# A change to a kernel

A Trainium2 kernel in raw Bass. Each change is traced through the code before it is run; then its result is given, and at the end why.

## The inputs

From the reference program:

~~~python
kernel_name = 'mk_xattn_ffn_d4_seqx_r4_4eba3b'
~~~

The reference program's inputs, by name, type and shape:

~~~text
x: float32 [4, 1024, 256]
ctx_1024: float32 [4, 77, 256]
mask_BxS2_if0: int32 [4, 77]
mask_BxS2_ik0: int32 [4, 77]
L0_xattn_Wq: float32 [256, 256]
L0_xattn_Wk: float32 [128, 256]
L0_xattn_Wv: float32 [256, 256]
L0_xattn_Wo: float32 [256, 256]
L0_xattn_lambda_q1: float32 [128]
L0_xattn_lambda_k1: float32 [128]
L0_xattn_lambda_q2: float32 [128]
L0_xattn_lambda_k2: float32 [128]
L0_ffn_ln1_g: float32 [256]
L0_ffn_ln1_b: float32 [256]
L0_ffn_ln2_g: float32 [256]
L0_ffn_ln2_b: float32 [256]
L0_ffn_Wq: float32 [256, 256]
L0_ffn_bq: float32 [256]
L0_ffn_Wk: float32 [256, 256]
L0_ffn_bk: float32 [256]
L0_ffn_Wv: float32 [256, 256]
L0_ffn_bv: float32 [256]
L0_ffn_Wp: float32 [256, 256]
L0_ffn_bp: float32 [256]
L0_ffn_gate_W: float32 [256, 8]
L0_ffn_gate_b: float32 [8]
L0_ffn_exp_W1: float32 [8, 256, 1024]
L0_ffn_exp_b1: float32 [8, 1024]
L0_ffn_exp_W2: float32 [8, 1024, 256]
L0_ffn_exp_b2: float32 [8, 256]
L1_xattn_Wq: float32 [256, 256]
L1_xattn_Wk: float32 [256, 256]
L1_xattn_Wv: float32 [256, 256]
L1_xattn_Wo: float32 [256, 256]
L1_xattn_bo: float32 [256]
L1_ffn_W1: float32 [1024, 256]
L1_ffn_b1: float32 [1024]
L1_ffn_W2: float32 [256, 1024]
L1_ffn_b2: float32 [256]
L2_xattn_Wq: float32 [256, 256]
L2_xattn_bq: float32 [256]
L2_xattn_Wk: float32 [256, 256]
L2_xattn_bk: float32 [256]
L2_xattn_Wv: float32 [256, 256]
L2_xattn_bv: float32 [256]
L2_xattn_Wo: float32 [256, 256]
L2_xattn_bo: float32 [256]
L2_ffn_W_exp: float32 [256, 1024]
L2_ffn_b_exp: float32 [1024]
L2_ffn_up_weights: float32 [10, 512, 2, 2]
L2_ffn_up_bias: float32 [1024]
L2_ffn_down_weights: float32 [10, 512, 2, 2]
L2_ffn_W_con: float32 [1024, 256]
L2_ffn_b_con: float32 [256]
L2_ffn_down_bias: float32 [256]
L3_xattn_q_w: float32 [256, 256]
L3_xattn_q_b: float32 [256]
L3_xattn_k_w: float32 [256, 256]
L3_xattn_k_b: float32 [256]
L3_xattn_v_w: float32 [256, 256]
L3_xattn_v_b: float32 [256]
L3_ffn_Wq: float32 [256, 1024]
L3_ffn_bq: float32 [1024]
L3_ffn_Wk: float32 [256, 1024]
L3_ffn_bk: float32 [1024]
L3_ffn_Wv: float32 [256, 1024]
L3_ffn_bv: float32 [1024]
L3_ffn_Wr: float32 [256, 16]
L3_ffn_br: float32 [16]
L3_ffn_Wo: float32 [256, 256]
L3_ffn_bo: float32 [256]
~~~

## The kernel

This version passes the check below. Parts that the changes do not touch are left out, as marked.

~~~python
from contextlib import ExitStack
import concourse.bass as bass
from concourse import mybir
import numpy as np
P = 128
NB, T, D, TC = 4, 1024, 256, 77
NT = T // P
KD = D // P
CH = 512
HID = 4 * D
NM = HID // P
NE = 8
# ... lines 13 to 19 stand in the diff
EPS = 1e-5
LAM0 = 0.8 - 0.6 * float(np.exp(-0.3 * 12))
WS = 64.0
BIG = 60000.0
# ... lines 24 to 26 left out
NP = 5
TCH = CH // P
LAG = 4.0
# ... lines 30 to 34 left out
F32, F16, I32, U32 = mybir.dt.float32, mybir.dt.float16, mybir.dt.int32, mybir.dt.uint32
ALU, ACT, AX = mybir.AluOpType, mybir.ActivationFunctionType, mybir.AxisListType.X
FLAT = ["A0q", "A0o", "B0q", "B0k", "B0v", "C1q", "D2q", "E3q", "C1o", "D2o"]
PADDED = ["B0p", "F3o"]
CTXW = ["A0k", "A0v", "C1k", "C1v", "D2k", "D2v", "E3k", "E3v"]
BROW = ["B0v", "B0p", "C1o", "D2v", "D2o", "E3v", "F3o", "L2con", "L2down"] + [f"e{e}" for e in range(NE)]
# ... lines 41 to 43 left out
NBC = BC_E1 + NE * NM
LOW, HIGH = 7, 3
XL = ["C1", "D2", "E3"]
PADDED_KEYS = ["C1", "D2"]
FLAT_N, PAD_N = KD * D, GH * D
N_LOADS = 13
UP_RING, DOWN_RING = 5, 3
class Ledger:
    def __init__(self, known):
        self.count, self.value, self.slot, self.freed = {}, {}, {}, {}
        self.known = known
# ... lines 55 to 67 left out
def own_attention_steps(route):
    order = [(t, j) for pair in ((0, 7), (1, 6), (2, 5), (3, 4)) for j in range(GH) for t in pair]
    spread = [4, 6, 6, 6, 5, 5, 0, 0]
    steps = [("S", 0, t, j) for t in range(NT) for j in range(GH)] + [("MT", 0)]
    for g in range(NG):
        ahead = [("S", g + 1) + o for o in order] if g + 1 < NG else []
        for kt in range(NT):
# ... lines 75 to 91 left out
def chunk_steps(c):
    steps, now = [], [LAG * c]
# ... lines 94 to 105 left out
        add(1.5 if L in PADDED_KEYS else 2.0, "Q", L, c, 1)
        add(0.0 if L in PADDED_KEYS else 1.0, "LD", L, c, 0)
        add(0.0 if L in PADDED_KEYS else 4.0, "LD", L, c, 1)
# ... lines 109 to 127 left out
        for kind, t, at in (("H1", 0, 0.0), ("H1", 1, 1.4), ("QZ", 0, 2.8), ("H1", 2, 5.0), ("QZ", 1, 6.4), ("HR", 0, 6.4), ("HQ", 0, 7.4), ("H1", 3, 8.6),
                            ("H2", 0, 8.8), ("QZ", 2, 10.0), ("HR", 1, 10.0), ("HQ", 1, 11.0), ("H2", 1, 12.4), ("QZ", 3, 13.6), ("HR", 2, 13.6),
                            ("HQ", 2, 14.6), ("H2", 2, 16.0), ("HR", 3, 17.2), ("HQ", 3, 18.2), ("H2", 3, 19.6)):
# ... lines 131 to 146 left out
    return steps
def chain_steps():
    return [step for at, step in sorted(chunk_steps(0) + chunk_steps(1), key=lambda s: s[0])]
def last_attention_steps():
    steps = [("S", 0, t, c) for t in range(NT) for c in range(2)] + [("MT", 0)]
# ... lines 152 to 171 stand in the diff
        def sb(name, shape, dt):
            return ctx.enter_context(nc.sbuf_tensor(name, shape, dt))
# ... lines 174 to 176 left out
        Wp = sb("weights_padded", [P, len(PADDED), 2, GH, D], F16)
# ... lines 178 to 180 left out
        RT = sb("butterflied_W_con_turned", [P, NM, D], F32)
        X = sb("x_tokens", [P, NT, D], F32)
        H = sb("h_tokens", [P, NT, D], F32)
# ... lines 184 to 192 left out
        ident = sb("ident", [P, P], F16)
        big = sb("big_ident", [P, P], F16)
# ... lines 195 to 201 stand in the diff
        upb = sb("up_bias_whole", [P, NM], F32)
        gateW = sb("gate_W", [P, 2, KD, NE], F16)
        gateb = sb("gate_b", [P, NE], F32)
        iota = sb("iota", [P, NE], F32)
# ... lines 206 to 228 left out
        gcol = sb("gates_by_row", [P, 8], F32)
        arena = sb("arena", [P, 16 * 1024], F32)
        def area(kb, n, dt=F32, rows=P):
            v = arena[0:rows, int(kb * 256):int(kb * 256) + (n if dt == F32 else n // 2)]
            return v if dt == F32 else v.bitcast(dt)
# ... lines 234 to 244 left out
        tmp = area(60, T)
# ... lines 246 to 250 left out
        ON = area(44, 2 * NG * T, F16).rearrange("p (s g c) -> p s g c", s=2, g=NG)
# ... lines 252 to 306 left out
        pi = {n: i for i, n in enumerate(PADDED)}
# ... lines 308 to 322 left out
        xq = [area(32 * c + 24, TCH * D, F16).rearrange("p (t d) -> p t d", d=D) for c in range(2)]
# ... lines 324 to 337 stand in the diff
        q_mats = QS[:, :, :, :].rearrange("p b h c -> p (b h c)").bitcast(F32).rearrange("p (n m c) -> p n m c", m=NM, c=P)
# ... lines 339 to 376 left out
        def did(name, *key):
            inc = 16 if name[:3] in ("ld_", "st_") else 1
            return sems[name], led.mark(name, key, inc)
        def of(name, *key, batch=None):
            return sems[name], led.at(name, key, batch)
        def slot(*key):
            return SLOT[led.slot[led.full(key)]]
        def released(key, name, by):
            led.freed[led.full(key)] = (name, led.full(by))
# ... lines 386 to 403 left out
        def _(sp):
# ... lines 405 to 420 left out
            sp.wait_ge(once["mixed_up"], 2 * NM)
# ... lines 422 to 428 stand in the diff
                             (F3Wr[:], A["F3_Wr"]), (F3br[:], A["F3_br"])]:
# ... lines 430 to 461 left out
            sp.wait_ge(once["first"], 32)
# ... lines 463 to 474 left out
            def stacks(L, own, g):
                buf = g % 3
                if g >= 3:
                    sp.wait_ge(*of("pe", L, "ST", g - 3, NT - 1 if own else 0, GH - 1))
# ... lines 479 to 495 left out
            def sums(L, ot, g, rows):
                n = len(range(*rows.indices(P)))
                w = n * T // P
                sp.wait_ge(*of("act", L, "ot", g, 1))
                sp.dma_start(rsum[:, g, 0:w], ot[rows, :].rearrange("j (a b) -> j a b", b=w)).then_inc(*did(f"ld_s{g}", L))
                sp.wait_ge(*of("dve", L, "rinv", g))
                sp.dma_start(ot[rows, :].rearrange("j (a b) -> j a b", b=w), rinv[:, g, 0:w]).then_inc(*did(f"ld_r{g}", L))
# ... lines 503 to 545 left out
            for b in range(NB):
# ... lines 547 to 570 left out
                if b + 1 == NB:
                    sp.wait_ge(*of("pe", "B0", "PV", NG - 1, NT - 1, 1))
# ... lines 573 to 576 left out
                if b + 1 < NB:
                    sp.wait_ge(*of("pe", "B0", "PV", NG - 1, NT - 1, 1))
# ... lines 579 to 641 left out
            with sp.Fori(0, NB) as b:
# ... lines 643 to 650 left out
                sp.wait_ge(*of("pe", "E3", "PV", 1, NG - 1))
# ... lines 652 to 657 left out
                for m in range(KD):
                    spill("F3", m)
                    for n, (dst, src) in enumerate([(QS[0:DS, 0], d_q[0]), (QS[DS:P, 0], d_q[1]), (KS[0:DS, 0], d_k[0]),
                                                    (KS[DS:P, 0], d_k[0]), (QS[0:DS, 1], d_q[0]), (KS[0:DS, 1], d_k[1])]):
                        sp.dma_start(dst[:, 2 * m:2 * m + 2], src[m * P:(m + 1) * P].rearrange("(h i) c -> i h c", i=DS)
                                     ).then_inc(*did(f"ld_stack{m}", "F3", n))
                max_rows("F3", 0)
                sp.wait_ge(*of("dve", "KP", "D2"))
                load_whole_keys(d_kx[1:][bs].rearrange("o s n p c -> (o s) n p c"))
# ... lines 667 to 673 stand in the diff
                    sp.dma_start(result[:, 2 * p:2 * p + 2], X[:, 2 * p:2 * p + 2]).then_inc(*did("st_out", p))
                sp.wait_ge(*of("dve", "final"))
                phase_end()
        @block.tensor
        def _(pe):
            holder, turn = {}, {"A": 0, "S": 0, "SB": 0}
            def claim(kind, *key):
                name = kind
                if kind in turn:
                    ring = ("S0", "S1", "B0", "B1") if kind == "SB" else (kind + "0", kind + "1")
                    name = ring[turn[kind] % len(ring)]
                    turn[kind] += 1
                led.slot[led.full(key)] = name
                if name in holder:
                    reader = led.known.freed[holder[name]] if known else None
                    pe.wait_ge(sems[reader[0] if known else "act"], led.known.value[reader] if known else 1)
                holder[name] = led.full(key)
                return SLOT[name]
# ... lines 692 to 694 left out
            def split3(o, left, right, first, last, **kw):
                pe.matmul(o, left[0], right[0], start=first, stop=False, **kw)
                pe.matmul(o, left[0], right[1], start=False, stop=False, **kw)
                return pe.matmul(o, left[1], right[0], start=False, stop=last, **kw)
            def bias_rows(o, name, n, idt=None, last=True, **kw):
                row = (ident if idt is None else idt)[:, bi[name]:bi[name] + 1].to_broadcast([P, n])
                pe.matmul(o, row, BR[:, 0], start=False, stop=False, **kw)
                return pe.matmul(o, row, BR[:, 1], start=False, stop=last, **kw)
            def parts(t, *i):
                return t[(slice(None), 0) + i], t[(slice(None), 1) + i]
# ... lines 705 to 725 left out
            pe.matmul(PS[:, UP_RING - 1, 0:2], onesf[:], wsc[:, 0:2], start=True, stop=True).then_inc(once["pe"], 1)
# ... lines 727 to 757 left out
            def expert_places(b):
# ... lines 759 to 762 left out
                pe.matmul(s[:, NT * NE:2 * NT * NE], onesf[:], chosen, start=True, stop=True).then_inc(*did("pe", "RT", "places"))
                led.batch = now
            banks = [None] * (NT // 2)
            def output_part(L, kind, g, on, w, bias):
                if kind == "WS":
                    pe.wait_ge(*of("dve", L, "onlo", g))
                for p, name in enumerate(("S0", "S1", "B0", "B1")):
                    if (p >= 2) != (kind == "WB"):
                        continue
                    if g == 0:
                        banks[p] = claim(name, L, "W", p)
                    for i in range(2):
                        o = banks[p][:, i * D:(i + 1) * D]
                        t = 2 * p + i
                        split3(o, parts(on, g, slice(t * P, (t + 1) * P)), (w[0:on.shape[0], 0, g, :], w[0:on.shape[0], 1, g, :]),
                               g == 0 and i == 0, False, skip_group_check=True)
                        if bias and g == 0:
                            bias_rows(o, bias, P, last=False, skip_group_check=True)
            def output_last(L, g, on, w):
                pe.wait_ge(*of("dve", L, "onlo", g))
                for t in range(NT):
                    mm = split3(banks[t // 2][:, (t % 2) * D:(t % 2 + 1) * D], parts(on, g, slice(t * P, (t + 1) * P)),
# ... lines 785 to 790 stand in the diff
                    project(N, (L, "k", m), wflat(L + "k", m))
                for t in range(NT):
                    s = claim("S", L, "v", t)
                    for k in range(KD):
                        split3(s[:, 0:D], parts(XT, k, slice(t * P, (t + 1) * P)),
                               (Wf[:, wi[L + "v"], 0, k, :], Wf[:, wi[L + "v"], 1, k, :]), k == 0, False)
                    bias_rows(s[:, 0:D], L + "v", P).then_inc(*did("pe", L, "v", t))
                steps = own_attention_steps(led.batch > 0)
                ring = {s[1:]: n % NP for n, s in enumerate(s for s in steps if s[0] == "ST")}
                for step in steps:
# ... lines 801 to 826 left out
                    elif kind == "ST":
# ... lines 828 to 842 left out
                        mm.then_inc(*did("pe", L, "ST", g, kt, j))
                    elif kind == "PV":
                        kt, c = step[2:]
                        if kt == 0 and c == 0:
                            acc = [claim("B0", L, "PVacc", g, 0), claim("B1", L, "PVacc", g, 1)]
                            if g == 0:
                                pe.wait_ge(*of("act", L, "vp", NT - 1))
                        if c == 0 or kt >= NT // 2:
                            pe.wait_ge(*of("act", L, "exp", g, kt, GH - 1))
                        a = max(kt * P, c * CH)
                        final = kt == NT // 2 * (c + 1) - 1
                        for j in range(GH):
                            v = VP[:, kt, g * GH + j, :]
                            p = PR[:, ring[g, kt, j], a:(c + 1) * CH]
                            mm = pe.matmul(acc[c][QUARTER * j:QUARTER * (j + 1), a - c * CH:CH], v, p, start=kt == 0, stop=final,
                                           tile_position=(0, QUARTER * j))
                        mm.then_inc(*did("pe", L, "PV", g, kt, c))
                    elif kind == "NB":
                        s = claim("A", L, "NB", g)
                        pe.wait_ge(*of(f"ld_r{g}", L))
# ... lines 863 to 1096 left out
            def experts():
# ... lines 1098 to 1128 left out
                acc = [None]
# ... lines 1130 to 1153 left out
            with pe.Fori(0, NB):
# ... lines 1155 to 1166 left out
                pe.matmul(s[:, 0:HS], onesf[0:1, :], rt[0:1, 48:48 + HS], start=True, stop=True).then_inc(*did("pe", "F", "G"))
# ... lines 1168 to 1187 left out
                for step in last_attention_steps():
# ... lines 1189 to 1203 left out
                    elif kind == "ST":
# ... lines 1205 to 1209 left out
                        for c in range(2):
                            pe.matmul(s[:, c * CH:(c + 1) * CH], KS[:, 0, h, kt * P:(kt + 1) * P], QS[:, 0, h, c * CH:(c + 1) * CH],
                                      start=True, stop=False)
                            mm = pe.matmul(s[:, c * CH:(c + 1) * CH], KS[0:MROW + 2, 1, h, kt * P:(kt + 1) * P],
# ... lines 1214 to 1238 stand in the diff
            def ctx_hi(w):
                if w >= 4:
                    act.wait_ge(once["ctx_lo"], w - 3)
                act.activation(ctx_split[:, w, 0], stage_ctx[:, w], ACT.Copy, scale=WS).then_inc(once["ctx_hi"], 1)
            for i in range(LOW):
                for m in range(NM):
                    n = i * NM + m
                    act.wait_ge(once["mixed_up"], n + 1)
                    act.activation(rows_e[:, m], PS[:, n % UP_RING, 0:D + 1], ACT.Copy).then_inc(once["put_up"], 1)
# ... lines 1248 to 1252 left out
            for i in range(LOW):
                for g in range(NM // 2):
                    n = i * (NM // 2) + g
                    act.wait_ge(once["mixed_down"], n + 1)
                    act.activation(rows_c[:, 2 * g:2 * g + 2], PS[:, UP_RING + n % DOWN_RING, :].rearrange("p (m d) -> p m d", d=D), ACT.Copy).then_inc(once["put_down"], 1)
                if i < 5:
                    act.activation(Wf[:, 2 * i:2 * i + 2, 0].rearrange("p w k d -> p w (k d)"),
                                   stage_flat[:, 2 * i * FLAT_N:2 * (i + 1) * FLAT_N].rearrange("p (w n) -> p w n", n=FLAT_N), ACT.Copy, scale=WS).then_inc(once["flat_hi"], 1)
                if i == 5:
                    act.wait_ge(once["weights_pad"], 16)
                    act.activation(Wp[:, :, 0].rearrange("p w k d -> p w (k d)"), stage_pad.rearrange("p (w n) -> p w n", n=PAD_N),
                                   ACT.Copy, scale=WS).then_inc(once["pad_hi"], 1)
# ... lines 1265 to 1272 left out
            def x_hi(N):
                for c in range(2):
                    act.wait_ge(*of("pe", "T", N, c))
                    act.activation(XT[:, 0, :, c * CH:(c + 1) * CH], both(slot("T", N, c)), ACT.Copy).then_inc(*did("act", N, "xhi", c))
# ... lines 1277 to 1295 left out
            def expert_hi(i, w):
# ... lines 1297 to 1299 left out
                elif led.batch:
                    act.wait_ge(*of("pe", "B0", "ST", NG - 1, NT - 1, GH - 1, batch=led.batch - 1))
                act.activation(w_split[:, w, 0], w_f32[:, w], ACT.Copy, scale=WS).then_inc(*did("act", "whi", i, w))
            def second_share(b):
                now, led.batch = led.batch, b
                act.wait_ge(*of("dve", "RT", "gap"))
                act.activation(gexp, gap, ACT.Exp).then_inc(*did("act", "RT", "exp"))
                led.batch = now
            def exps(L, steps):
                n = 0
                for step in steps:
                    if step[0] == "ST":
                        _, g, kt, j = step
                        act.wait_ge(*of("pe", L, "ST", g, kt, j))
                        if n >= NP:
                            g0, k0, j0 = [s[1:] for s in steps if s[0] == "ST"][n - NP]
                            act.wait_ge(*of("pe", L, "PV", g0, k0, 1))
                        act.activation(PR[:, n % NP, kt * P:T], slot(L, "ST", g, kt, j)[:, kt * P:T],
                                       ACT.Exp).then_inc(*did("act", L, "exp", g, kt, j))
# ... lines 1319 to 1322 left out
                    elif step[0] == "PV" and step[2:] == (NT - 1, 1):
                        g = step[1]
                        act.wait_ge(*of("pe", L, "PV", g, step[2], 1))
                        if g >= 2:
                            act.wait_ge(*of("dve", L, "onf", g - 2))
                        for c in range(2):
                            act.activation(OT[g][:, c * CH:(c + 1) * CH], slot(L, "PVacc", g, c), ACT.Copy).then_inc(*did("act", L, "ot", g, c))
                            released((L, "PVacc", g, c), "act", (L, "ot", g, c))
            def own_attention(L):
                q_k_f32(L)
                act.wait_ge(*of("dve", L, "ones"))
# ... lines 1334 to 1339 left out
            def context_keys():
                act.wait_ge(*of("ld_kvw", "context", NB - 1))
                act.activation(cts[:, 0], ct4, ACT.Copy).then_inc(*did("act", "cts_hi"))
# ... lines 1343 to 1353 left out
            def chain_step(kind, N, c, *i):
# ... lines 1355 to 1405 left out
                elif kind == "HQ":
# ... lines 1407 to 1410 left out
                    act.activation(hqT[c][:, t % 2], slot("L1", "HQ", c, t).bitcast(F16)[:, 0:HID], ACT.Copy).then_inc(*did("act", "L1", "hqT", c, t))
# ... lines 1412 to 1417 left out
            def difference_attention():
                act.activation(CT[:, 0, :, 0:TC], CTf[:], ACT.Copy).then_inc(*did("act", "cthi"))
# ... lines 1420 to 1422 left out
                act.activation(KP0[:, 0, 0:TC], slot("K0")[:, 0:TC], ACT.Copy, scale=1.0 / WS).then_inc(*did("act", "kp0hi"))
                act.wait_ge(*of("pe", "V0"))
                act.activation(VP0[0:TC, 0, :], slot("V0")[0:TC, 0:D], ACT.Copy, scale=1.0 / WS).then_inc(*did("act", "vp0hi"))
                for w in range(2):
                    expert_hi(0, w)
                for h in range(2):
                    act.wait_ge(*of("pe", "A", "Q", h))
                    act.activation(q0[:, 0, h], slot("A", "Q", h), ACT.Copy, scale=float(P) ** -0.5 / WS).then_inc(*did("act", "A", "qhi", h))
# ... lines 1431 to 1441 left out
                act.activation(AT0[0:TC, 0, :], slot("A", "PT")[0:TC], ACT.Copy).then_inc(*did("act", "A", "pthi"))
                for m in range(KD):
                    act.wait_ge(*of("pe", "A", "O", m))
                    act.activation(AO0[:, 0, m], slot("A", "O", m), ACT.Copy).then_inc(*did("act", "A", "ohi", m))
# ... lines 1446 to 1493 left out
            with act.Fori(0, NB):
# ... lines 1495 to 1503 left out
                act.wait_ge(*of("ld_sel", HS - 1))
                for w in range(3):
                    for k in range(KD):
                        act.activation(Wsel[:, w, 0, k].rearrange("p (h d) -> p h d", h=HS), Wst[:, w, k], ACT.Copy, scale=WS).then_inc(*did("act", "F", "wsel_hi", w, k))
                act.wait_ge(*of("dve", "F", "qkscale"))
                before = None
                for m in range(KD):
                    for w, n in enumerate("qk"):
                        act.wait_ge(*of("pe", "F3", n, m))
                        if before:
                            act.wait_ge(*of("dve", "F3", *before))
# ... lines 1515 to 1524 stand in the diff
                n = 0
                for step in last_attention_steps():
                    if step[0] == "ST":
# ... lines 1528 to 1546 stand in the diff
            pool.memset(onesf[:], 1.0).then_inc(once["pool"], 1)
            pool.memset(mpart[:], -3.0e38).then_inc(once["pool"], 1)
# ... lines 1549 to 1584 left out
                    add_rows(i - 2)
            pool.wait_ge(*of("st_y", NTILE - 1, TC4 - 1))
# ... lines 1587 to 1592 stand in the diff
            count = 0
            def then(ins, complete=True):
# ... lines 1595 to 1600 left out
            def high_stage(rows, e, s, turned, first):
# ... lines 1602 to 1608 left out
                for q, (a, b_) in enumerate(pairs):
                    dve.tensor_scalar(high_t[:, 0, q, 0:n], rows[:, a], w[:, q, 0:1], None, ALU.mult).then_inc(once["high"], 1)
                    c = 1 if turned else 2
                    dve.tensor_scalar(high_t[:, 1, q, 0:n], rows[:, a], w[:, q, c:c + 1], None, ALU.mult).then_inc(once["high"], 1)
                dve.wait_ge(once["high"], n_high + 8)
                for q, (a, b_) in enumerate(pairs):
                    c = 2 if turned else 1
                    dve.scalar_tensor_tensor(rows[:, a], rows[:, b_], w[:, q, c:c + 1], high_t[:, 0, q, 0:n], ALU.mult, ALU.add).then_inc(once["high"], 1)
                n_high += 12
                dve.wait_ge(once["high"], n_high)
                for q, (a, b_) in enumerate(pairs):
                    dve.scalar_tensor_tensor(rows[:, b_], rows[:, b_], w[:, q, 3:4], high_t[:, 1, q, 0:n], ALU.mult, ALU.add).then_inc(once["high"], 1)
# ... lines 1621 to 1630 left out
            dve.wait_ge(once["load"], 16 * N_LOADS)
# ... lines 1632 to 1638 left out
            for i in range(5):
                dve.wait_ge(once["flat_hi"], i + 1)
                lo = dve.scalar_tensor_tensor(Wf[:, 2 * i:2 * i + 2, 1].rearrange("p w k d -> p w (k d)"),
# ... lines 1642 to 1675 left out
            def step(*key):
                return did("dve", *key)
# ... lines 1678 to 1684 left out
            def norm(N, src, dst):
# ... lines 1686 to 1692 left out
                dve.reciprocal(rstd[:], sd[:]).then_inc(*step(N, "rstd"))
# ... lines 1694 to 1698 left out
            def norm_twice():
                var2, rstd2, rboth = sm[:, 136:144], sm[:, 144:152], sm[:, 152:160]
                for t in range(NT):
                    dve.wait_ge(*of("dve", "B1", "bn", t))
                    dve.bn_aggr(mv[:, t], stats[:, t]).then_inc(*(step("B1", "mv") if t == NT - 1 else step("B1", "ag", t)))
                dve.wait_ge(*of("act", "B1", "sd"))
                dve.reciprocal(rstd[:], sd[:]).then_inc(*step("B1", "rstd"))
                dve.wait_ge(*of("dve", "B1", "rstd"))
                dve.tensor_tensor(var2, rstd[:], rstd[:], ALU.mult).then_inc(*step("B", "squares"))
                dve.wait_ge(*of("dve", "B", "squares"))
                dve.tensor_tensor(var2, var2, mv[:, :, 1], ALU.mult).then_inc(*step("B", "mv"))
# ... lines 1710 to 1712 left out
                dve.tensor_tensor(rboth, rstd[:], rstd2, ALU.mult).then_inc(*step("B", "both"))
# ... lines 1714 to 1721 left out
                        dve.tensor_reduce(xmean[:, c], both(slot("T", N, c)), AX, ALU.add).then_inc(*step(N, "xmean", c))
                    half = slice(c * CH, (c + 1) * CH)
                    dve.tensor_tensor(XT[:, 1, :, half], both(slot("T", N, c)), XT[:, 0, :, half], ALU.subtract).then_inc(*step(N, "xlo", c))
                    released(("T", N, c), "dve", (N, "xlo", c))
            def halves(src, hi, lo, ready, key):
                dve.wait_ge(*ready)
                dve.tensor_copy(hi, src).then_inc(*step(*key, "hi"))
                dve.wait_ge(*of("dve", *key, "hi"))
                dve.tensor_tensor(lo, src, hi, ALU.subtract).then_inc(*step(*key))
# ... lines 1731 to 1754 left out
                    dve.scalar_tensor_tensor(q0[:, 1, h], slot("A", "Q", h), float(P) ** -0.5 / WS, q0[:, 0, h], ALU.mult,
                                             ALU.subtract).then_inc(*step("A", "qlo", h))
# ... lines 1757 to 1762 left out
                        dve.tensor_reduce(sm[:, 2 * t:2 * t + 2], slot("A", "S", t)[:, 0:2 * TC].rearrange("p (h c) -> p h c", h=2), AX, ALU.max,
                                          negate=True).then_inc(*step("A", "m", t))
# ... lines 1765 to 1769 left out
                        dve.tensor_tensor(sm[:, 48 + u:49 + u], sm[:, 33 + 2 * u:34 + 2 * u], lamt[:, 5:6], ALU.mult).then_inc(*step("A", "r1", u))
                        dve.wait_ge(*of("dve", "A", "r1", u))
                        dve.tensor_scalar(A0[:, u], E0[:, u % 2, 1], sm[:, 48 + u:49 + u], None, ALU.mult).then_inc(*step("A", "p1", u))
# ... lines 1773 to 1776 left out
                dve.tensor_tensor(AT0[0:TC, 1], slot("A", "PT")[0:TC], AT0[0:TC, 0], ALU.subtract).then_inc(*step("A", "ptlo"))
# ... lines 1778 to 1780 left out
                    dve.tensor_tensor(AO0[:, 1, m], slot("A", "O", m), AO0[:, 0, m], ALU.subtract).then_inc(*step("A", "olo", m))
# ... lines 1782 to 1785 left out
                dve.tensor_scalar(sm[:, 128:136], sm[:, 120:128], (1.0 - LAM0) / WS, None, ALU.mult).then_inc(*step("A", "rw"))
# ... lines 1787 to 1791 left out
                    dve.scalar_tensor_tensor(X[:, t], slot("A", "W", t)[:, 0:D], sm[:, 128 + t:129 + t], H[:, t], ALU.mult,
                                             ALU.add).then_inc(*step("A", "x", t))
# ... lines 1794 to 1796 left out
            def maxima(L, step_):
                g, t, j = step_[1:]
                for c in range(((t + 1) * P + CH - 1) // CH):
# ... lines 1800 to 1803 left out
                    last = (L, "S", g, t, j, c)
# ... lines 1805 to 1816 left out
            def inverse_sums(L, g, w):
                dve.wait_ge(*of(f"ld_s{g}", L))
                dve.reciprocal(rinv[:, g, 0:w], rsum[:, g, 0:w]).then_inc(*step(L, "rinv", g))
            def normalised(L, g):
                dve.wait_ge(*of("pe", L, "NB", g))
                dve.tensor_tensor(tmp, OT[g], slot(L, "NB", g), ALU.mult).then_inc(*step(L, "onf", g))
# ... lines 1823 to 1825 left out
            def own_attention(L, dst, follows):
# ... lines 1827 to 1830 left out
                last = None
                for s in own_attention_steps(led.batch > 0):
                    if s[0] == "S":
                        last = maxima(L, s)
# ... lines 1835 to 1920 left out
            def chain_step(kind, N, c, *i):
# ... lines 1922 to 1946 left out
                        dve.tensor_reduce(xmean[:, c], both(slot("T", N, c)), AX, ALU.add).then_inc(*step(N, "xmean", c))
                    dve.tensor_tensor(XT[:, 1, :, tokens(c)], both(slot("T", N, c)), XT[:, 0, :, tokens(c)], ALU.subtract).then_inc(*step(N, "xlo", c))
# ... lines 1949 to 1966 left out
                elif kind == "TO":
# ... lines 1968 to 1973 left out
                    inverse = rinv[:, n].unsqueeze(2).broadcast_to([P, QUARTER, DH])
# ... lines 1975 to 1981 left out
                    if L == "E3":
                        dve.wait_ge(*of("dve", L, "on", c, p))
                        old = X[:, TCH * c:TCH * (c + 1), 2 * GH * DH * p:2 * GH * DH * (p + 1)]
# ... lines 1985 to 1993 left out
                elif kind == "W":
# ... lines 1995 to 1997 left out
                    new, old = (x[:, n:n + 2].rearrange("p t d -> p (t d)") for x in (X, H if L == "C1" else X))
                    dve.scalar_tensor_tensor(new, slot(L, "W", c, p), 1.0 / WS, old, ALU.mult, ALU.add).then_inc(*step(L, "x", c, p))
# ... lines 2000 to 2031 left out
            def residual(L, dst, follows, src):
# ... lines 2033 to 2038 left out
                for p in range(NT // 2):
                    dve.wait_ge(*of("pe", L, "W", p))
                    pair, old = (x[:, 2 * p:2 * p + 2].rearrange("p t d -> p (t d)") for x in (dst, src))
                    dve.scalar_tensor_tensor(pair, slot(L, "W", p), 1.0 / WS, old, ALU.mult, ALU.add).then_inc(*step(L, "x", p))
# ... lines 2043 to 2069 left out
            def expert_places(b):
# ... lines 2071 to 2081 left out
                before, total = (slot("RT", "places")[:, 64 * n:64 * n + 64].rearrange("p (t e) -> p t e", e=NE) for n in range(2))
# ... lines 2083 to 2089 left out
                    routing_step(("slot", i), dve.tensor_reduce(slot_all[:, b, :, i], part, AX, ALU.add))
# ... lines 2091 to 2103 left out
                        dve.tensor_scalar(yt[:, i % 2, c], slot("D", i, c // 2)[:, (c % 2) * D:(c % 2 + 1) * D], taken[i % 4][:, c, 1:2], None,
                                          ALU.mult).then_inc(*step("y", i, c))
# ... lines 2106 to 2122 left out
            for b in range(NB):
# ... lines 2124 to 2128 left out
                dve.wait_ge(*of("dve", "B1", "xn", NT - 1))
# ... lines 2130 to 2145 left out
            with dve.Fori(0, NB):
# ... lines 2147 to 2167 left out
                small_step("gcol", dve.tensor_copy(gcol[:, 0:4], slot("F", "G")[:, 0:4]))
# ... lines 2169 to 2175 left out
                dve.wait_ge(*of("ld_sel", HS - 1))
# ... lines 2177 to 2181 left out
                for i in range(2):
                    r = slice(DS * i, DS * (i + 1))
                    small_step(("bs", i), dve.tensor_scalar(bsel[r].rearrange("p (m w) -> p m w", m=KD), head_bias[r].rearrange("p (m i) w -> p m i w", i=2)[:, :, i],
                                                            WS, None, ALU.mult))
                small_step("qkscale", dve.tensor_tensor(bsel[:], bsel[:], gcol[:, 4:8], ALU.mult))
# ... lines 2187 to 2193 stand in the diff
                for s in last_attention_steps():
                    if s[0] == "S":
                        _, h, t, c = s
                        dve.wait_ge(*of("pe", "F3", "S", h, t, c))
                        dve.tensor_reduce(mpart[:, t, c:c + 1], slot("F3", "S", h, t, c), AX, ALU.max).then_inc(*frees("dve", "F3", "S", h, t, c))
                    elif s[0] == "MT":
                        h = s[1]
                        minus_max_rows("F3", h, ("F3", "S", h, NT - 1, 1), NT)
                        minus_max_parts("F3", h, NT)
                        if h == 2:
# ... lines 2204 to 2218 stand in the diff
                batch_end(dve, "dve")
        return led
def halves_of(w):
    return w.reshape(KD, P, -1).transpose(1, 0, 2).reshape(P, -1)
def by_heads(w, heads, width, tall, groups):
    out = np.zeros((heads, tall, w.shape[1]), np.float32)
    out[:, :width] = w.reshape(heads, width, -1)
    return out.reshape(groups, -1, w.shape[1])
def with_next(a):
    return np.concatenate([a, a[:1]])
def layouts(i):
    f = {k: np.asarray(v) for k, v in i.items()}
    z = np.zeros
    pad_k = z((D, D), np.float32)
    pad_k[:, :P] = f["L0_xattn_Wk"].T
    mats = {"A0q": f["L0_xattn_Wq"].T, "A0o": f["L0_xattn_Wo"].T, "A0k": pad_k, "A0v": f["L0_xattn_Wv"].T,
            "B0q": f["L0_ffn_Wq"], "B0k": f["L0_ffn_Wk"], "B0v": f["L0_ffn_Wv"],
            "C1q": f["L1_xattn_Wq"].T, "C1k": f["L1_xattn_Wk"].T, "C1v": f["L1_xattn_Wv"].T,
            "D2q": f["L2_xattn_Wq"].T, "D2k": f["L2_xattn_Wk"].T, "D2v": f["L2_xattn_Wv"].T,
# ... lines 2238 to 2244 stand in the diff
    cols = {"B0q": f["L0_ffn_bq"], "B0k": f["L0_ffn_bk"], "D2q": f["L2_xattn_bq"], "D2k": f["L2_xattn_bk"], "E3q": f["L3_xattn_q_b"],
            "E3k": f["L3_xattn_k_b"], "ln1_g": f["L0_ffn_ln1_g"], "ln1_b": f["L0_ffn_ln1_b"], "ln2_g": f["L0_ffn_ln2_g"], "ln2_b": f["L0_ffn_ln2_b"]}
    w_exp = z((P, NM, D + 1), np.float32)
    w_exp[:, :, :D] = f["L2_ffn_W_exp"].T.reshape(NM, P, D).transpose(1, 0, 2)
    w_exp[:, :, D] = f["L2_ffn_b_exp"].reshape(NM, P).T
    up, down = f["L2_ffn_up_weights"].reshape(LOW + HIGH, -1), f["L2_ffn_down_weights"].reshape(LOW + HIGH, -1)
    low = z((2, LOW, P, NM, P), np.float32)
    for s in range(LOW):
        j = np.arange(P // 2)
        place = [j // 2 ** s * 2 ** (s + 1) + j % 2 ** s + i * 2 ** s for i in range(2)]
        for o in range(2):
            for i in range(2):
                low[0, s][place[i], :, place[o]] = up[s].reshape(NM, P // 2, 2, 2)[:, :, o, i].T
                low[1, LOW - 1 - s][place[o], :, place[i]] = down[s].reshape(NM, P // 2, 2, 2)[:, :, o, i].T
    high = [w[LOW:].reshape(HIGH, NM // 2, P, 4).transpose(2, 0, 1, 3).reshape(P, -1) for w in (up, down)]
    eye = np.eye(P, dtype=np.float32)
    k_, q_ = np.arange(P)[:, None], np.arange(P)[None, :]
    causal = np.stack([np.where(q_ > k_, -BIG, 0.0), np.where(k_ > q_, -BIG, 0.0)], 1).astype(np.float16)
# ... lines 2263 to 2270 stand in the diff
    qs = z((MROW - 48, 2, GH, T), np.float16)
    qs[0] = BIG
    ks = z((MROW + 2 - 48, 2, GH, T), np.float16)
    ks[MROW - 48:] = 1.0
    route = z((P, 200), np.float32)
# ... lines 2276 to 2285 left out
    for n, b in enumerate(("bq", "bk")):
        heads[:, :, 3 * KD * DS + n] = np.tile(f["L3_ffn_" + b].reshape(NH, DS), (1, P // DS))
# ... lines 2288 to 2291 left out
    a = {
# ... lines 2293 to 2301 left out
        "exp_W1": f["L0_ffn_exp_W1"].reshape(NE, KD, P, HID).transpose(0, 2, 1, 3).reshape(NE, P, -1),
        "exp_W2": f["L0_ffn_exp_W2"].reshape(NE, NM, P, D).transpose(0, 2, 1, 3).reshape(NE, P, -1),
        "exp_b1": f["L0_ffn_exp_b1"].reshape(NE, NM, P).transpose(0, 2, 1), "c_route": route, "c_none": none,
        "L1_W1": halves_of(f["L1_ffn_W1"].T), "L1_W2": f["L1_ffn_W2"].T.reshape(NM, P, D).transpose(1, 0, 2).reshape(P, -1),
        "L1_b1": f["L1_ffn_b1"].reshape(1, -1), "L1_b2": f["L1_ffn_b2"].reshape(1, -1),
        "W_exp": w_exp, "W_con": f["L2_ffn_W_con"].reshape(NM, P, D).transpose(1, 0, 2),
# ... lines 2308 to 2314 stand in the diff
STAGES = ("A", "B", "M", "C", "L1", "D", "L2", "E", "F")
# ... lines 2316 to 2328 left out
~~~

## The check

Each version is built for the chip and then run in the instruction-level simulator with its race detector on. The run must end, and the outputs must be finite and agree with the reference within bounds. A version can fail by a data race, a semaphore race, a deadlock, NaN or inf, wrong values, a read of memory that it has not written, or a refusal by the build. The simulator fills memory that was never written with NaN and refuses most reads of bytes that still belong to an earlier tile.

## Change 1, to the kernel above

~~~diff
--- before.py
+++ after.py
@@ -13,7 +13,7 @@
 NH, DH = 16, 16
 NG, GH = 4, 4
 TX = 104
-TV = 96
+ADD = 384
 HS, DS = 4, 64
 HEADW = 3 * KD * DS + 2 + DS
 QUARTER = 32
@@ -152,20 +152,21 @@
     for h in range(HS):
         ahead = [("S", h + 1, t, c) for t in range(NT) for c in range(2)] if h + 1 < HS else []
         for kt in range(NT):
-            steps += [("ST", h, kt)] + ahead[:1]
+            steps += [("ST", h, kt)] + ahead[:2]
             if kt:
-                steps += [("PV", h, kt - 1, 0)] + ahead[1:2] + [("PV", h, kt - 1, 1)] + ahead[2:3]
-            else:
-                steps += ahead[1:3]
+                steps += [("PV", h, kt - 1)]
+            steps += ahead[2:3]
             del ahead[:3]
+            if kt > 1:
+                steps += [("PA", h, kt - 1)]
             if h + 1 < HS and kt == 6:
                 steps += [("MT", h + 1)]
-            if h and kt == 2:
-                steps += [("RINV", h - 1)]
+            if h and kt == 1:
+                steps += [("SB", h - 1)]
             if h and kt == 3:
-                steps += [("NB", h - 1)]
-        steps += [("PV", h, NT - 1, 0), ("PV", h, NT - 1, 1)]
-    return steps + [("WS", 0), ("WS", 1), ("RINV", HS - 1), ("WS", 2), ("WB", 0), ("WB", 1), ("WB", 2), ("NB", HS - 1), ("WL",)]
+                steps += [("ON", h - 1)]
+        steps += [("PV", h, NT - 1)]
+    return steps + [("SB", HS - 1), ("WS", 0), ("WS", 1), ("WS", 2), ("ON", HS - 1), ("WB", 0), ("WB", 1), ("WB", 2), ("WL",)]
 def build(nc, A, out, known, stages):
     led = Ledger(known)
     with ExitStack() as ctx:
@@ -195,7 +196,6 @@
         small = sb("small_ident", [P, P], F16)
         causal = sb("causal", [P, 2, P], F16)
         E4 = sb("spread_sums", [P, P], F32)
-        E64 = sb("spread_sums_last", [TV, TV], F32)
         onesf = sb("ones_f32", [P, P], F32)
         BR = sb("bias_rows", [P, 2, D], F16)
         BC = sb("bias_columns", [P, NBC], F32)
@@ -324,14 +324,15 @@
         xqT = [area(32 * c + 26, KD * CH, F16).rearrange("p (k c) -> p k c", k=KD) for c in range(2)]
         XTf = [area(32 * c, KD * CH).rearrange("p (k c) -> p k c", k=KD) for c in range(2)]
         gT = [area(32 * c + 4, NM * CH).rearrange("p (m c) -> p m c", m=NM) for c in range(2)]
-        VP4 = area(0, NT * HS * TV).rearrange("p (t h d) -> p t h d", h=HS, d=TV)
+        VP4 = area(0, NT * HS * DS).rearrange("p (t h d) -> p t h d", h=HS, d=DS)
         picked_heads = area(12, HS * HEADW).rearrange("p (h n) -> p h n", h=HS)
         Wst = picked_heads[:, :, 0:3 * KD * DS].rearrange("p h (w k d) -> p w k h d", w=3, k=KD)
         head_bias = picked_heads[:, :, 3 * KD * DS:3 * KD * DS + 2]
         Wsel = area(20, 3 * 2 * KD * D, F16).rearrange("p (w s k d) -> p w s k d", w=3, s=2, k=KD)
         PR4 = area(16, NP * T).rearrange("p (n c) -> p n c", c=T)
-        OT4 = [area(36, T, rows=TV), area(40, T, rows=TV)]
-        ON4 = area(44, 2 * HS * T, F16, rows=TV).rearrange("p (s g c) -> p s g c", s=2, g=HS)
+        OT4 = [area(36, CH), area(38, CH)]
+        PA4 = [area(40, T), area(52, T)]
+        ON4 = area(44, 2 * HS * CH, F16).rearrange("p (s g c) -> p s g c", s=2, g=HS)
         bsel = sb("selected_biases", [P, 4], F32)
         bvr = picked_heads[0:1, :, 3 * KD * DS + 2:HEADW]
         bvh = area(26, 2 * D, F16, rows=1).rearrange("p (s d) -> p s d", s=2)
@@ -422,7 +423,7 @@
             load_low(1, 1)
             sp.dma_start(identf[:], A["c_ident"]).then_inc(once["ident"], 16)
             for dst, src in [(ident[:], A["c_ident16"]),
-                             (causal[:], A["c_causal"]), (E4[:], A["c_E4"]), (E64[:], A["c_E64"]), (iota[:], A["c_iota"]),
+                             (causal[:], A["c_causal"]), (E4[:], A["c_E4"]), (iota[:], A["c_iota"]),
                              (BC[:, 0:NBC], A["bcol"]), (gateb[:], A["gate_b"].partition_broadcast(P)),
                              (epsc[:], A["c_eps"]), (brf[0:len(BROW), :], A["brow"]),
                              (gwf[:], A["gate_W"]), (lamr[:, 0:4 * P], A["lam"].partition_broadcast(P)),
@@ -667,7 +668,6 @@
                 for h in range(HS):
                     if h + 1 < HS:
                         max_rows("F3", h + 1)
-                    sums("F3", OT4[h % 2], h, slice(DS, DS + 1, 1))
                 result = out[bs].rearrange("o (t p) d -> p (o t) d", p=P)
                 for p in range(NT // 2):
                     sp.wait_ge(*of("dve", "F3", "x", p))
@@ -785,6 +785,23 @@
                                 (w[0:on.shape[0], 0, g, :], w[0:on.shape[0], 1, g, :]), False, True, skip_group_check=True)
                     if t % 2:
                         mm.then_inc(*did("pe", L, "W", t // 2))
+            def head_output(t, h, first, last):
+                r = slice(t // TCH * DS, t // TCH * DS + DS)
+                w = Wp[r, pi["F3o"]]
+                return split3(banks[t // 2][:, (t % 2) * D:(t % 2 + 1) * D], parts(ON4[r], h, slice(t % TCH * P, (t % TCH + 1) * P)),
+                              (w[:, 0, h, :], w[:, 1, h, :]), first, last, skip_group_check=True, tile_position=(r.start, 0))
+            def last_output_part(kind, h):
+                if kind == "WS":
+                    pe.wait_ge(*of("dve", "F3", "onlo", h))
+                for p, name in enumerate(("S0", "S1", "B0", "B1")):
+                    if (p >= 2) != (kind == "WB"):
+                        continue
+                    if h == 0:
+                        banks[p] = claim(name, "F3", "W", p)
+                    for i in range(2):
+                        head_output(2 * p + i, h, h == 0 and i == 0, False)
+                        if h == 0:
+                            bias_rows(banks[p][:, i * D:(i + 1) * D], "F3o", P, last=False, skip_group_check=True)
             def own_attention(N, L):
                 for m in range(KD):
                     project(N, (L, "q", m), wflat(L + "q", m), 0 if m else 8)
@@ -1214,25 +1231,33 @@
                                            QS[0:MROW + 2, 1, h, c * CH:(c + 1) * CH], start=False, stop=True)
                         mm.then_inc(*did("pe", "F3", "ST", h, kt))
                     elif kind == "PV":
-                        kt, c = step[2:]
-                        if kt == 0 and c == 0:
-                            acc = [claim("B0", "F3", "PVacc", h, 0), claim("B1", "F3", "PVacc", h, 1)]
+                        kt = step[2]
+                        if kt == 0:
+                            acc = claim(f"B{h % 2}", "F3", "PVacc", h)
                             if h == 0:
                                 pe.wait_ge(*of("act", "F3", "vp", NT - 1))
-                        if c == 0:
-                            pe.wait_ge(*of("act", "F3", "exp", h, kt))
-                        pe.matmul(acc[c][0:TV], VP4[:, kt, h, :], PR4[:, (h * NT + kt) % NP, c * CH:(c + 1) * CH],
-                                  start=kt == 0, stop=kt == NT - 1).then_inc(*did("pe", "F3", "PV", h, kt, c))
-                    elif kind == "NB":
-                        s = claim("A", "F3", "NB", h)
-                        pe.wait_ge(*of(f"ld_r{h}", "F3"))
+                        pe.wait_ge(*of("act", "F3", "exp", h, kt))
                         for c in range(2):
-                            mm = pe.matmul(s[0:TV, c * CH:(c + 1) * CH], E64[:], OT4[h % 2][:, c * CH:(c + 1) * CH], start=True, stop=True)
-                        mm.then_inc(*did("pe", "F3", "NB", h))
+                            mm = pe.matmul(acc[DS * c:DS * (c + 1)], VP4[:, kt, h, :], PR4[:, (h * NT + kt) % NP, c * CH:(c + 1) * CH],
+                                           start=kt == 0, stop=kt == NT - 1, tile_position=(0, DS * c))
+                        mm.then_inc(*did("pe", "F3", "PV", h, kt))
+                    elif kind == "SB":
+                        s = claim(f"B{h % 2}" if h + 1 < HS else "A", "F3", "SB", h)
+                        pe.wait_ge(*of("dve", "F3", "PA", h, NT - 2))
+                        pe.wait_ge(*of("pool", "F3", "PA", h, NT - 2))
+                        for n, p in enumerate((PA4[h % 2], PR4[:, (h * NT + NT - 1) % NP])):
+                            for c in range(2):
+                                mm = pe.matmul(s[DS * c:DS * (c + 1), 0:CH], onesf[:, 0:DS], p[:, c * CH:(c + 1) * CH], start=n == 0, stop=n == 1,
+                                               tile_position=(0, DS * c))
+                        mm.then_inc(*did("pe", "F3", "SB", h))
                     elif kind in ("WS", "WB"):
-                        output_part("F3", kind, h, ON4, Wp[:, pi["F3o"]], "F3o")
+                        last_output_part(kind, h)
                     elif kind == "WL":
-                        output_last("F3", HS - 1, ON4, Wp[:, pi["F3o"]])
+                        pe.wait_ge(*of("dve", "F3", "onlo", HS - 1))
+                        for t in range(NT):
+                            mm = head_output(t, HS - 1, False, True)
+                            if t % 2:
+                                mm.then_inc(*did("pe", "F3", "W", t // 2))
                 batch_end(pe, "pe")
         @block.scalar
         def _(act):
@@ -1515,10 +1540,9 @@
                         before = (n + "lo", m)
                         act.activation(tmp, slot("F3", n, m), ACT.Identity, bias=bsel[:, 2 * m + w:2 * m + w + 1],
                                        scale=gcol[:, 4 + 2 * m + w:5 + 2 * m + w]).then_inc(*frees("act", "F3", n, m))
-                act.wait_ge(*of("dve", "F3", "ones"))
                 for t in range(NT):
                     act.wait_ge(*of("pe", "F3", "v", t))
-                    act.activation(VP4[:, t, :, 0:DS], slot("F3", "v", t)[:, 0:D].rearrange("p (h d) -> p h d", d=DS), ACT.Copy,
+                    act.activation(VP4[:, t], slot("F3", "v", t)[:, 0:D].rearrange("p (h d) -> p h d", d=DS), ACT.Copy,
                                    scale=1.0 / WS).then_inc(*did("act", "F3", "vp", t))
                     released(("F3", "v", t), "act", ("F3", "vp", t))
                 act.wait_ge(*of("pe", "F3", "v", NT - 1))
@@ -1528,19 +1552,21 @@
                         _, h, kt = step
                         act.wait_ge(*of("pe", "F3", "ST", h, kt))
                         if n >= NP:
-                            act.wait_ge(*of("pe", "F3", "PV", (n - NP) // NT, (n - NP) % NT, 1))
+                            old, k = divmod(n - NP, NT)
+                            act.wait_ge(*(of("pe", "F3", "PV", old, k) if k + 1 < NT else of("pe", "F3", "SB", old)))
+                            if k + 1 < NT:
+                                for name in ("dve", "pool"):
+                                    act.wait_ge(*of(name, "F3", "PA", old, max(k, 1)))
                         act.activation(PR4[:, n % NP], slot("F3", "ST", h, kt), ACT.Exp).then_inc(*did("act", "F3", "exp", h, kt))
                         released(("F3", "ST", h, kt), "act", ("F3", "exp", h, kt))
                         n += 1
-                    elif step[0] == "PV" and step[2:] == (NT - 1, 1):
+                    elif step[0] == "PV" and step[2] == NT - 1:
                         h = step[1]
-                        act.wait_ge(*of("pe", "F3", "PV", h, NT - 1, 1))
+                        act.wait_ge(*of("pe", "F3", "PV", h, NT - 1))
                         if h >= 2:
                             act.wait_ge(*of("dve", "F3", "onf", h - 2))
-                        for c in range(2):
-                            act.activation(OT4[h % 2][:, c * CH:(c + 1) * CH], slot("F3", "PVacc", h, c)[0:TV], ACT.Copy
-                                           ).then_inc(*did("act", "F3", "ot", h, c))
-                            released(("F3", "PVacc", h, c), "act", ("F3", "ot", h, c))
+                        act.activation(OT4[h % 2], slot("F3", "PVacc", h), ACT.Copy).then_inc(*did("act", "F3", "ot", h))
+                        released(("F3", "PVacc", h), "act", ("F3", "ot", h))
                 batch_end(act, "act")
         @block.gpsimd
         def _(pool):
@@ -1587,6 +1613,15 @@
             pool_end()
             led.phase, led.batch = 2, 0
             with pool.Fori(0, NB):
+                for h in range(HS):
+                    for kt in range(1, NT - 1):
+                        pool.wait_ge(*of("act", "F3", "exp", h, kt))
+                        if kt > 1:
+                            pool.wait_ge(*of("pool", "F3", "PA", h, kt - 1))
+                        elif h >= 2:
+                            pool.wait_ge(*of("pe", "F3", "SB", h - 2))
+                        total, p, q = (x[:, ADD:T] for x in (PA4[h % 2], PR4[:, (h * NT + kt) % NP], PR4[:, (h * NT + kt - 1) % NP]))
+                        pool.tensor_tensor(total, p, total if kt > 1 else q, ALU.add).then_inc(*did("pool", "F3", "PA", h, kt))
                 pool_end()
         @block.vector
         def _(dve):
@@ -2187,7 +2222,6 @@
                 small_step("bv_hi", dve.tensor_scalar(bvh[:, 0].rearrange("p (h d) -> p h d", h=HS), bvr, WS, None, ALU.mult))
                 small_step("bv_lo", dve.scalar_tensor_tensor(bvh[:, 1].rearrange("p (h d) -> p h d", h=HS), bvr, WS,
                                                                bvh[:, 0].rearrange("p (h d) -> p h d", h=HS), ALU.mult, ALU.subtract))
-                dve.memset(VP4[:, :, :, DS:TV], 1.0).then_inc(*step("F3", "ones"))
                 for m in range(KD):
                     for n, hl in (("q", qhl), ("k", khl)):
                         halves(tmp, hl[:, 0, m], hl[:, 1, m], of("act", "free", "F3", n, m), ("F3", n + "lo", m))
@@ -2204,15 +2238,25 @@
                             dve.wait_ge(*of("pe", "D2", "S", 1, NG - 1, TCH - 1))
                             dve.wait_ge(*of("ld_keys", 1))
                             pad_keys("C1")
-                    elif s[0] == "RINV":
-                        inverse_sums("F3", s[1], NT)
-                    elif s[0] == "NB":
+                    elif s[0] == "PA":
+                        _, h, kt = s
+                        dve.wait_ge(*of("act", "F3", "exp", h, kt))
+                        if kt > 1:
+                            dve.wait_ge(*of("dve", "F3", "PA", h, kt - 1))
+                        elif h >= 2:
+                            dve.wait_ge(*of("pe", "F3", "SB", h - 2))
+                        total, p, q = (x[:, 0:ADD] for x in (PA4[h % 2], PR4[:, (h * NT + kt) % NP], PR4[:, (h * NT + kt - 1) % NP]))
+                        dve.tensor_tensor(total, p, total if kt > 1 else q, ALU.add).then_inc(*step("F3", "PA", h, kt))
+                    elif s[0] == "ON":
                         h = s[1]
-                        dve.wait_ge(*of("pe", "F3", "NB", h))
-                        dve.scalar_tensor_tensor(tmp[0:TV], OT4[h % 2], gcol[0:TV, h:h + 1], slot("F3", "NB", h)[0:TV], ALU.mult,
-                                                 ALU.mult).then_inc(*step("F3", "onf", h))
-                        released(("F3", "NB", h), "dve", ("F3", "onf", h))
-                        halves(tmp[0:TV], ON4[:, 0, h], ON4[:, 1, h], of("dve", "F3", "onf", h), ("F3", "onlo", h))
+                        inverse, normalised_head = tmp[:, 0:CH], tmp[:, CH:T]
+                        dve.wait_ge(*of("pe", "F3", "SB", h))
+                        dve.reciprocal(inverse, slot("F3", "SB", h)[:, 0:CH]).then_inc(*step("F3", "inverse", h))
+                        released(("F3", "SB", h), "dve", ("F3", "inverse", h))
+                        dve.wait_ge(*of("act", "F3", "ot", h))
+                        dve.wait_ge(*of("dve", "F3", "inverse", h))
+                        dve.scalar_tensor_tensor(normalised_head, OT4[h % 2], gcol[:, h:h + 1], inverse, ALU.mult, ALU.mult).then_inc(*step("F3", "onf", h))
+                        halves(normalised_head, ON4[:, 0, h], ON4[:, 1, h], of("dve", "F3", "onf", h), ("F3", "onlo", h))
                         dve.wait_ge(*of("dve", "F3", "onlo", h))
                 residual("F3", X, None, X)
                 dve.memset(rt[0:1, 95:96], 0.0).then_inc(*step("final"))
@@ -2238,7 +2282,7 @@
             "E3q": f["L3_xattn_q_w"].T, "C1o": f["L1_xattn_Wo"].T, "D2o": f["L2_xattn_Wo"].T, "E3k": f["L3_xattn_k_w"].T, "E3v": f["L3_xattn_v_w"].T}
     padded = {"B0p": f["L0_ffn_Wp"]}
     pads = [by_heads(padded[n], NH, DH, QUARTER, NG) for n in PADDED[:-1]]
-    pads.append(by_heads(f["L3_ffn_Wo"], HS, DS, P, HS))
+    pads.append(np.concatenate([f["L3_ffn_Wo"].reshape(HS, DS, -1)] * 2, 1))
     rows = {"B0v": f["L0_ffn_bv"], "B0p": f["L0_ffn_bp"], "C1o": f["L1_xattn_bo"], "D2v": f["L2_xattn_bv"], "D2o": f["L2_xattn_bo"],
             "E3v": f["L3_xattn_v_b"], "F3o": f["L3_ffn_bo"], "L2con": f["L2_ffn_b_con"], "L2down": f["L2_ffn_down_bias"]}
     rows.update({f"e{e}": f["L0_ffn_exp_b2"][e] for e in range(NE)})
@@ -2263,8 +2307,6 @@
     e4 = z((P, P), np.float32)
     for j in range(GH):
         e4[QUARTER * j + DH, QUARTER * j:QUARTER * (j + 1)] = 1.0
-    e64 = z((TV, TV), np.float32)
-    e64[DS] = 1.0
     kx = z((MROW + 2, len(XL), NH, TX), np.float16)
     kx[48, :, :, TC:] = -BIG
     kx[MROW:] = 1.0
@@ -2308,7 +2350,7 @@
         "low_up": low[0], "low_down": low[1], "high_w": np.concatenate(high, 1),
         "F3_heads": heads,
         "F3_Wr": f["L3_ffn_Wr"].reshape(KD, P, NH).transpose(1, 0, 2), "F3_br": f["L3_ffn_br"].reshape(1, -1),
-        "c_ident": eye, "c_ident16": eye.astype(np.float16), "c_causal": causal, "c_E4": e4, "c_E64": e64,
+        "c_ident": eye, "c_ident16": eye.astype(np.float16), "c_causal": causal, "c_E4": e4,
         "c_iota": np.tile(np.arange(NE, dtype=np.float32), (P, 1)), "c_eps": eps, "c_heads": (k_ // DH == np.arange(NH // KD)[None, :]).astype(np.float16), "c_kx": kx, "c_qs": qs, "c_ks": ks,
     }
     return {k: np.ascontiguousarray(v) for k, v in a.items()}
~~~

### Trace

1. The hunks in order.
- `TV` goes and `ADD = 384` comes.
- `last_attention_steps` drops RINV/NB, gains PA/SB/ON, and merges the two PV steps per kt.
- The `E64` tensor goes.
- `VP4` shrinks to 64 columns per head. `OT4` and `ON4` get smaller arena areas, and `PA4` is added.
- The setup loads lose `(E64[:], A["c_E64"])`.
- SP loses `sums("F3", ...)`.
- PE gains `head_output`/`last_output_part`. Its PV is column-tiled into one bank, and SB sums with `onesf`.
- ACT loses the `ones` wait, gets new PR4 waits, and makes one `ot` copy.
- Pool adds columns 384..1023, DVE columns 0..383. DVE ON takes reciprocals from PSUM.
- Host: `F3o` is duplicated over both partition halves, and `c_E64` goes.

2. Arena bytes per partition, in KiB: VP4 is 8·4·64·4 B = 8, at 0–8. PR4 is 5·4 = 20, at 16–36. OT4 is at 36–38 and 38–40. PA4[0] is at 40–44. ON4 is 2·4·512·2 B = 8, at 44–52. PA4[1] is at 52–56 and tmp at 60–64. `picked_heads` starts at 12. None of these overlap. Wsel (20–26) lies under PR4, but `act.wait_ge(*of("pe", "F3", "v", NT - 1))` precedes the first exp.

3. Does the new step list cover the sums? PA is emitted for kt-1 with kt = 2..7, so PA 1..6. PA 1 adds slots 0 and 1; PA 6 completes exps 0..6. SB adds PA4 and the slot of exp 7, so all eight are counted once. `ahead` has 16 entries taken three per kt and is empty after kt=5, before MT at kt=6. The coverage is right.

4. Can exp overwrite a PR4 slot too early? First trip n=5: old=0, k=0. ACT waits for PV(0,0) and for PA(0,1) of both adders, which read slots 0 and 1. Middle, n=12 (h=1, kt=4): k=7, so SB(0) is awaited, the only extra reader of exp 7. Last, n=31: old=3, k=2, so PV(3,2) and PA(3,2). PA4 reuse at h>=2 waits for SB(h-2) on both engines. Pool and DVE columns are disjoint, and each waits for its own previous PA. This closes.

5. Do PSUM banks B0/B1 collide? PVacc(0) takes B0. SB(0) claims B0 and waits for `ot` 0. PVacc(2) claims B0 and waits for `inverse` 0, which ON(0) issues at h=1, kt=3, well before. At the tail SB(3) claims an A slot, while WB claims B0 (freed by inverse 2) and B1 (freed by `ot` 3). Every claim has an earlier release.

6. Are the column tiles legal in one bank? The halves write partitions 0–63 and 64–127, so each start clears only its own quadrants; the Trainium skill's PSUM page puts the zero region at bank × quadrants written. Width 512 fp32 is exactly one bank. SB starts both halves at n=0 and accumulates both at n=1. No half loses its sum.

7. Do different row tiles meet in a bank? `t // TCH` is 0 for t=0..3, whose banks are p=0,1, and 1 for t=4..7, whose banks are p=2,3. Row tiles 0 and 64 therefore never share a bank. The bias matmul uses all 128 rows and overlaps both tiles' rows. Operands `ON4[r]` and `Wp[r]` start at the same partition, and the duplicated Wo supplies rows 64–127.

8. Is ON sound? `gcol` is produced through `onesf[0:1, :]` on all 128 partitions. `onf` waits for both `ot` and `inverse`; `halves` waits for `onf`. Each instruction has one PSUM input at most. The ON values are finite, since softmax sums are positive.

9. Do removed waits matter? With `sums` gone, SP keeps `max_rows`. ACT no longer needs `ones`, because VP4 has no ones column. The bodies of `pool_end`, `batch_end` and the semaphore tables are left out, so whether the new "pool" counts are reset in the loop is undetermined.

10. The removed setup load needs its count checked. The list before the change, lines 424 to 429: ident 1, causal 2, E4 3, E64 4, iota 5, BC 6, gateb 7, epsc 8, brf 9, gwf 10, lamr 11, F3Wr 12, F3br 13. Line 429 closes the list with `]:`. `identf` is outside it and counts on `once["ident"]`. The constant is `N_LOADS = 13`, and DVE does `dve.wait_ge(once["load"], 16 * N_LOADS)`, that is 208.

11. After the change the list has 12 entries, giving 12·16 = 192. Does the diff lower `N_LOADS`? No hunk touches that line: the first hunk ends at line 19, and the next begins at line 152. Could another DMA raise `once["load"]`? The loop body is left out, but 13 entries match the constant exactly. An extra increment in the old version would make 208 reachable before all loads had landed, a partial wait that the passing version could hardly hold. The Trainium skill's DMA page says only the full count shows that all data landed, which fits 13·16 being the full count.

12. Consequence: the semaphore stops at 192 and DVE blocks at 208 during setup, ahead of the first `flat_hi` wait. Everything DVE produces later (weight low halves, norms, x) never comes. ACT, PE, SP and pool then stand on their DVE waits. This is certain on every schedule and comes long before F3 code runs.

13. Weighing: the new F3 dataflow holds in the printed lines (steps 2–8). The one fault found is the stale load count, met first at kernel start. The forecast is a hang on `once["load"]`, 192 against 208. The remaining doubt is the unseen body of the load loop.

Verdict before the run: it deadlocks (chance of passing: 5 in 100).

### Result

The version deadlocked.

~~~text
DeadlockException: Deadlock detected!
simulate(): machine quiescent with 8 timeline(s) still parked — deadlock:
  The program has branches, so an instruction said to be still to come may never run.
  Core 0: DVE is stuck at I-23865 (TensorTensor, kernel.py:1669): u_load (Sem166) is 192 and must be >= 208. Everything found on this core that adds to it has run; SP I-82 (DMACopy, kernel.py:431) is the last in program order.
  Core 0: PL is stuck at I-22876 (ISA, kernel.py:403): go_pool (Sem205) is 0 and must be >= 1. SP I-110 (EventSemaphore, just before kernel.py:550) would add 1, but comes 6 instructions after I-102, where SP is stuck; 3 more instructions would add to it.
  Core 0: PE is stuck at I-2690 (EventSemaphore, just before kernel.py:731): u_high (Sem192) is 48 and must be >= 96. DVE I-23870 (TensorScalarPtr, kernel.py:1645) would add 1, but comes 3 instructions after I-23865, where DVE is stuck; 47 more instructions would add to it.
  Core 0: ACT is stuck at I-18987 (Activation, kernel.py:1291): u_lambda (Sem167) is 0 and must be >= 1. DVE I-23867 (TensorReduce, kernel.py:1670) would add 1, but comes 1 instruction after I-23865, where DVE is stuck.
  Core 0: SP is stuck at I-102 (DMACopy, kernel.py:462): u_staged (Sem186) is 0 and must be >= 1. DVE I-23935 (TensorScalarPtr, kernel.py:1676) would add 1, but comes 55 instructions after I-23865, where DVE is stuck.
~~~

## Trying a fix

Steps 10 and 11 found this. `u_load` is `once["load"]`: DVE at I-23865 needs 208, which is 16 times `N_LOADS = 13`, and the twelve loads left in the list give 192, with SP I-82 the last to add. PL, PE, ACT and SP only stand behind DVE. A repair has to lower the constant to 12.

~~~diff
--- before.py
+++ after.py
@@ -47,5 +47,5 @@
 PADDED_KEYS = ["C1", "D2"]
 FLAT_N, PAD_N = KD * D, GH * D
-N_LOADS = 13
+N_LOADS = 12
 UP_RING, DOWN_RING = 5, 3
 class Ledger:
~~~

With `N_LOADS = 12` the wait asks for 192, the full count of the twelve remaining loads, so DVE passes setup and the four engines behind it can move. No memory is added. The run now reaches the F3 code for the first time. Its slots and waits hold on the printed lines, but a left-out user of a removed name or step, the Pool counts across the loop and the row-tiled matmuls beside the full-row bias matmul remain unproven. Chance of passing: 77 in 100.

The patched version passed the check.

The pass confirms that the wait on `once["load"]` stood one load too high, and the F3 code behind it now passes in the simulator too; the version was not run on a chip. The patch cures the fault: 16·12 = 192 is still the full count, so DVE waits for every load. It gives up no overlap and no part of the change, and the printed lines show no second place to mend.

## Why change 1 failed

The rule that decides is that a wait for at least a count ends only if the increments that exist can reach that count. It comes from the arithmetic in the code. Before the change the list and `N_LOADS` agreed, and nothing in the code derives one from the other. A chip would hang too (not run): the Trainium skill's page on debugging hangs lists unsatisfiable semaphore waits as a cause.

The trace in hindsight. The forecast was right, by the real cause; steps 10 and 11 decided it. Two claims are false. Step 2 says "None of these overlap", but `picked_heads` holds 4·450·4 = 7200 bytes, so it runs from 12 to about 19 KiB and lies under the start of PR4 at 16, an overlap that the kernel already had before the change. Step 12 says "ACT, PE, SP and pool then stand on their DVE waits", but the message puts Pool on a semaphore that SP would raise, so Pool hangs on DVE only through SP.

Step 11 rested in part on the left-out loop body. The message closes that doubt, since everything found that adds to the load semaphore has run. Step 9 left the Pool counts and their reset open. The patched version differs from the failing one only in `N_LOADS`, so its pass clears them and the F3 dataflow of steps 3 to 8 in the simulator, though not on a chip.

To carry over. When a change removes or adds an entry in a list of DMAs that share one semaphore, recount the entries and compare 16 times that count with every wait written from a separate constant, such as `16 * N_LOADS`.
